# Decoder layer: V projections of the second batch row in the attention prologue, and the mixer's first loads issued during the FFN weight preparation

A Trainium2 kernel in raw Bass, reviewed for correctness before it was run.

## The reference

~~~python
import numpy as np
import jax
import jax.numpy as jnp
def _softmax(x, axis=-1):
    return jax.nn.softmax(x, axis=axis)
def _gelu(x):
    return jax.nn.gelu(x, approximate=True)
def _silu(x):
    return jax.nn.silu(x)
def _sigmoid(x):
    return jax.nn.sigmoid(x)
def _layernorm(x, axis=-1, eps=1e-05):
    m = jnp.mean(x, axis=axis, keepdims=True)
    v = jnp.var(x, axis=axis, keepdims=True)
    return (x - m) / jnp.sqrt(v + eps)
def _scatter_add(tgt, idx, src, axis=0):
    return tgt.at[idx].add(src)
def _segment_sum(src, seg, n):
    return jax.ops.segment_sum(src, seg, n)
kernel_name = 'mk_decoder_preln_d1_seqx_r4_e0f460'
def setup_inputs(seed: int=0):
    np.random.seed(seed)
    _w = jnp.asarray
    def _rec_inputs():
        import jax
        import jax.numpy as jnp
        _rk = jax.random.key(seed)
        x = 0.0003765 + 1 * jax.random.normal(jax.random.fold_in(_rk, 1), (16, 256, 512), jnp.float32)
        _lenS = 256 - jax.random.randint(jax.random.fold_in(_rk, 7), (16,), 0, max(1, 256 // 4) + 1, jnp.int32)
        _lenS2 = 256 - jax.random.randint(jax.random.fold_in(_rk, 8), (16,), 0, max(1, 256 // 4) + 1, jnp.int32)
        _ctx_2048P = jax.random.normal(jax.random.fold_in(_rk, 11), (16, 16, 512), jnp.float32)
        _ctx_2048c = jax.random.dirichlet(jax.random.fold_in(_rk, 511), 0.3 * jnp.ones((16,), jnp.float32), (16, 256))
        _ctx_2048t = jnp.einsum('bsk,bkd->bsd', _ctx_2048c, _ctx_2048P)
        _ctx_2048t = _ctx_2048t * jax.lax.rsqrt(jnp.mean(jnp.square(_ctx_2048t)) + 1e-12) * 0.953939
        ctx_2048 = -0.000292821 + 1.00034 * (_ctx_2048t + 0.3 * jax.random.normal(jax.random.fold_in(_rk, 611), (16, 256, 512), jnp.float32))
        return (x, ctx_2048)
    x, ctx_2048 = _rec_inputs()
    def _L0_attn_setup():
        import jax, jax.numpy as jnp
        import numpy as np
        B, S, D = (2, 512, 512)
        H = 16
        HD = D // H
        SCALE = 1.0 / HD ** 0.5
        key = jax.random.key(seed)
        ks = jax.random.split(key, 9)
        std = 0.02
        return {'x': jax.random.normal(ks[0], (B, S, D), dtype=jnp.float32), 'q_w': jax.random.normal(ks[1], (D, D), dtype=jnp.float32) * std, 'q_b': jax.random.normal(ks[2], (D,), dtype=jnp.float32) * std, 'k_w': jax.random.normal(ks[3], (D, D), dtype=jnp.float32) * std, 'k_b': jax.random.normal(ks[4], (D,), dtype=jnp.float32) * std, 'v_w': jax.random.normal(ks[5], (D, D), dtype=jnp.float32) * std, 'v_b': jax.random.normal(ks[6], (D,), dtype=jnp.float32) * std, 'o_w': jax.random.normal(ks[7], (D, D), dtype=jnp.float32) * std, 'o_b': jax.random.normal(ks[8], (D,), dtype=jnp.float32) * std}
    _L0_attn_all = _L0_attn_setup()
    _L0_attn_in = {k: v for k, v in _L0_attn_all.items() if k in ('q_w', 'q_b', 'k_w', 'k_b', 'v_w', 'v_b', 'o_w', 'o_b')}
    del _L0_attn_all
    def _L0_xattn_setup():
        import jax, jax.numpy as jnp
        import numpy as np
        key = jax.random.key(seed)
        k1, k2, k3, k4, k5 = jax.random.split(key, 5)
        B, D_MODEL, L = (2, 256, 512)
        HEAD_DIM = 8
        H = D_MODEL // HEAD_DIM
        return {'k': jax.random.normal(k1, (B, D_MODEL, L), dtype=jnp.float32), 'v': jax.random.normal(k2, (B, D_MODEL, L), dtype=jnp.float32), 'q': jax.random.normal(k3, (B, D_MODEL, L), dtype=jnp.float32), 'ssm_kernel': jax.random.normal(k4, (H, L), dtype=jnp.float32), 'D': jax.random.normal(k5, (H,), dtype=jnp.float32), 'head_dim': HEAD_DIM}
    _L0_xattn_all = _L0_xattn_setup()
    _L0_xattn_in = {k: v for k, v in _L0_xattn_all.items() if k in ('ssm_kernel', 'D')}
    del _L0_xattn_all
    def _L0_ffn_setup():
        import jax, jax.numpy as jnp
        import numpy as np
        QMAX = 127.0
        EPS = 1e-08
        def _quant_dequant(v, axis):
            scale = jnp.max(jnp.abs(v), axis=axis, keepdims=True) / QMAX
            scale = jnp.maximum(scale, EPS)
            q = jnp.clip(jnp.round(v / scale), -QMAX, QMAX)
            return q * scale
        def _ste(v, axis):
            return v + jax.lax.stop_gradient(_quant_dequant(v, axis) - v)
        key = jax.random.key(seed)
        k1, k2, k3 = jax.random.split(key, 3)
        H, I = (512, 1408)
        x = jax.random.normal(k1, (4, 512, H), dtype=jnp.float32)
        w_gate_up = jax.random.normal(k2, (2 * I, H), dtype=jnp.float32) * H ** (-0.5)
        w_down = jax.random.normal(k3, (H, I), dtype=jnp.float32) * I ** (-0.5)
        return {'x': x, 'w_gate_up': w_gate_up, 'w_down': w_down}
    _L0_ffn_all = _L0_ffn_setup()
    _L0_ffn_in = {k: v for k, v in _L0_ffn_all.items() if k in ('w_gate_up', 'w_down')}
    del _L0_ffn_all
    return {'x': x, 'ctx_2048': ctx_2048, 'L0_attn_q_w': _L0_attn_in['q_w'], 'L0_attn_q_b': _L0_attn_in['q_b'], 'L0_attn_k_w': _L0_attn_in['k_w'], 'L0_attn_k_b': _L0_attn_in['k_b'], 'L0_attn_v_w': _L0_attn_in['v_w'], 'L0_attn_v_b': _L0_attn_in['v_b'], 'L0_attn_o_w': _L0_attn_in['o_w'], 'L0_attn_o_b': _L0_attn_in['o_b'], 'L0_xattn_ssm_kernel': _L0_xattn_in['ssm_kernel'], 'L0_xattn_D': _L0_xattn_in['D'], 'L0_ffn_w_gate_up': _L0_ffn_in['w_gate_up'], 'L0_ffn_w_down': _L0_ffn_in['w_down']}
def reference(x, ctx_2048, L0_attn_q_w, L0_attn_q_b, L0_attn_k_w, L0_attn_k_b, L0_attn_v_w, L0_attn_v_b, L0_attn_o_w, L0_attn_o_b, L0_xattn_ssm_kernel, L0_xattn_D, L0_ffn_w_gate_up, L0_ffn_w_down):
    import jax
    import jax.numpy as jnp
    def _L0_attn_ref(x, q_w, q_b, k_w, k_b, v_w, v_b, o_w, o_b):
        import jax, jax.numpy as jnp
        import numpy as np
        B, S, D = (2, 512, 512)
        H = 16
        HD = D // H
        SCALE = 1.0 / HD ** 0.5
        b, s, _ = x.shape
        dtype = x.dtype
        q = (x @ q_w.T + q_b).reshape(b, s, H, HD).transpose(0, 2, 1, 3)
        k = (x @ k_w.T + k_b).reshape(b, s, H, HD).transpose(0, 2, 1, 3)
        v = (x @ v_w.T + v_b).reshape(b, s, H, HD).transpose(0, 2, 1, 3)
        scores = jnp.einsum('bhqd,bhkd->bhqk', q, k) * SCALE
        causal = jnp.triu(jnp.ones((s, s), dtype=bool), k=1)
        scores = jnp.where(causal[None, None], -jnp.inf, scores)
        attn = jax.nn.softmax(scores.astype(jnp.float32), axis=-1).astype(dtype)
        out = jnp.einsum('bhqk,bhkd->bhqd', attn, v)
        out = out.transpose(0, 2, 1, 3).reshape(b, s, H * HD)
        return out @ o_w.T + o_b
    def _L0_xattn_ref(k, v, q, ssm_kernel, D, head_dim):
        import jax, jax.numpy as jnp
        import numpy as np
        B, HD, L = k.shape
        H = HD // head_dim
        fft_size = 2 * L
        k_ = k.reshape(B, H, head_dim, L)
        v_ = v.reshape(B, H, head_dim, L)
        q_ = q.reshape(B, H, head_dim, L)
        kv = jnp.einsum('bhil,bhjl->bijhl', k_, v_)
        kv_f = jnp.fft.rfft(kv, n=fft_size)
        kernel_f = jnp.fft.rfft(ssm_kernel, n=fft_size)
        y = jnp.fft.irfft(kv_f * kernel_f, n=fft_size)[..., :L]
        out = y + kv * D[None, None, None, :, None]
        out = jnp.einsum('bijhl,bhil->bjhl', out, q_)
        out = jnp.transpose(out, (0, 2, 1, 3)).reshape(B, H * head_dim, L)
        return out.astype(k.dtype)
    def _L0_ffn_ref(x, w_gate_up, w_down):
        import jax, jax.numpy as jnp
        import numpy as np
        QMAX = 127.0
        EPS = 1e-08
        def _quant_dequant(v, axis):
            scale = jnp.max(jnp.abs(v), axis=axis, keepdims=True) / QMAX
            scale = jnp.maximum(scale, EPS)
            q = jnp.clip(jnp.round(v / scale), -QMAX, QMAX)
            return q * scale
        def _ste(v, axis):
            return v + jax.lax.stop_gradient(_quant_dequant(v, axis) - v)
        I = w_down.shape[1]
        xq = _ste(x, axis=-1)
        w1q = _ste(w_gate_up, axis=-1)
        gate_up = jnp.einsum('bsh,oh->bso', xq, w1q)
        gate, up = (gate_up[..., :I], gate_up[..., I:])
        h = jax.nn.silu(gate) * up
        hq = _ste(h, axis=-1)
        w2q = _ste(w_down, axis=-1)
        return jnp.einsum('bsi,oi->bso', hq, w2q)
    x = x + _L0_attn_ref(_layernorm(x, axis=-1), L0_attn_q_w, L0_attn_q_b, L0_attn_k_w, L0_attn_k_b, L0_attn_v_w, L0_attn_v_b, L0_attn_o_w, L0_attn_o_b)
    x = x + _L0_xattn_ref(ctx_2048, ctx_2048, _layernorm(x, axis=-1), L0_xattn_ssm_kernel, L0_xattn_D, 8)
    x = x + _L0_ffn_ref(_layernorm(x, axis=-1), L0_ffn_w_gate_up, L0_ffn_w_down)
    return x
_drawn_inputs = setup_inputs
def setup_inputs(seed=0):
    import zlib
    import numpy as np
    out = dict(_drawn_inputs(seed))
    spreads = {}
    factors = {'L0_attn_q_w': 8.0,
     'L0_attn_q_b': 8.0,
     'L0_attn_k_w': 8.0,
     'L0_attn_k_b': 8.0,
     'L0_attn_v_b': 3.356,
     'L0_ffn_w_gate_up': 5.226,
     'L0_ffn_w_down': 5.201}
    for name, (base, spread) in spreads.items():
        noise = np.random.default_rng([zlib.crc32(name.encode()), seed]).standard_normal(out[name].shape)
        drawn = base * np.exp(spread * noise) if base else spread * noise
        out[name] = jnp.asarray(drawn.astype(out[name].dtype))
    for name, factor in factors.items():
        out[name] = (out[name] * factor).astype(out[name].dtype)
    return out
~~~

## The kernel before

This version passed the check below.

Parts that the change does not touch are left out, as marked.

~~~python
from contextlib import ExitStack
import concourse.bass as bass
from concourse import mybir
F32 = mybir.dt.float32
F32R = mybir.dt.float32r
F16 = mybir.dt.float16
BF16 = mybir.dt.bfloat16
ALU = mybir.AluOpType
ACT = mybir.ActivationFunctionType
AX_X = mybir.AxisListType.X
P = 128
B, S, D = 16, 256, 512
TT, DT = S // P, D // P
H, HD = 16, 32
HPT = P // HD
SCALE = 1.0 / HD ** 0.5
EPS_LN = 1e-5
PCOL = 3 * P
VW = HD + 1
VP = HD + 2
NH, HJ = 32, 8
LT = D // P
HB = 8
PAIRS = HJ * (HJ + 1) // 2
WRAP = HJ + HJ // 2
I_FF = 1408
CH = [(0, 512), (512, 512), (1024, 384)]
IT = I_FF // P
QMAX, EPS_Q = 127.0, 1e-8
MAGIC = 1.5 * 2.0 ** 23
def reached(eng, sem, value):
    if not isinstance(value, int) or value > 0:
        eng.wait_ge(sem, value)
def alone(eng, sem):
    eng.wait_ge(sem, 1)
ROUND = [("QK", 0, 1, 0, 1), ("QK", 1, 1, 2, 3), ("QK", 2, 1, 4, 5), ("QK", 3, 1, 6, 7), ("A", 0, -1, 8, 8), ("V", 0, 1, 8, 9),
         ("A", 1, -1, 10, 10), ("V", 1, 1, 10, 11), ("X", 0, 2, 12, 12), ("X", 1, 2, 13, 13),
         ("O", 0, -1, 13, 14), ("O", 1, -1, 14, 15)]
G = 3
JOBS0 = ([("X", m, 0, 0, 0) for m in range(TT)] + [("QK", m, 0, 0, 0) for m in range(DT)]
         + [("V", m, 0, 0, 0) for m in range(TT)] + [("X", m, 1, 0, 0) for m in range(TT)])
JOBS_END = [("A", 0, -1, 0, 0), ("A", 1, -1, 0, 0), ("O", 0, -1, 0, 0), ("O", 1, -1, 0, 0)]
LOOP0, LOOP1 = 2, B - 2
def round_jobs(i):
    return [j for j in ROUND if not isinstance(i, int) or 0 <= i + j[2] < B]
def count_before(i, size):
    if isinstance(i, int):
        return size(JOBS0) + sum(size(round_jobs(k)) for k in range(i))
    return i * size(ROUND) + (count_before(LOOP0, size) - LOOP0 * size(ROUND))
def jobs_before(i):
    return count_before(i, len)
def hi_before(i):
    return count_before(i, lambda jobs: sum(j[0] != "O" for j in jobs))
def first_bank(i):
    return jobs_before(i if isinstance(i, int) else LOOP0) % G
def x_before(i):
    n_o = 2 if not isinstance(i, int) or i > 1 else 0
    return jobs_before(i) - n_o
def decoder(nc, x, ctxr, kerpad, dvec, wqT, wkT, wvT, woT, bq, bk, bv, bo, w1, w2, eye, anti, mask, out):
    x1d = nc.dram_tensor("x_after_attention", (B, S, D), F32, kind="Internal").ap()
    with ExitStack() as top:
        eye_f = top.enter_context(nc.sbuf_tensor("eye_f", [P, P], F32))
        eye_b = top.enter_context(nc.sbuf_tensor("eye_b", [P, P], BF16))
        w_raw = [top.enter_context(nc.sbuf_tensor(f"w_raw{p}", [P, DT, D], F32)) for p in range(2)]
        ahead_in = top.enter_context(nc.semaphore("ahead_in"))
# ... lines 66 to 69 left out
def attention(nc, ctx, x, wqT, wkT, wvT, woT, bq, bk, bv, bo, w1, eye, mask, x1d, eye_f, eye_b, w_raw, ahead_in):
    sb = lambda n, s, d: ctx.enter_context(nc.sbuf_tensor(n, s, d))
    ps = lambda n, s, d: ctx.enter_context(nc.psum_tensor(n, s, d))
    sem = lambda n: ctx.enter_context(nc.semaphore(n))
# ... lines 74 to 144 left out
    SMALLS = [(bq_raw[:], bq), (bk_s[:], bk), (mask_f[:], mask), (bv_b[:], bv.broadcast_to([P, D])), (bo_b[:], bo.broadcast_to([P, D]))]
    SMALL = len(SMALLS)
# ... lines 147 to 152 left out
    with nc.Block() as block:
        @block.sync
        def _(sp):
            def load(i):
                alone(sp, started)
                reached(sp, xn_done, i * TT)
                sp.dma_start(x_in[:], x[bass.ds(i, 1)].rearrange("a (t p) d -> p (a t) d", p=P)).then_inc(x_loaded, 16)
            def load_weights(n, w):
                reached(sp, w_split, n - 1)
                sp.dma_start(raw[n], w.rearrange("(t p) o -> p t o", p=P)).then_inc(w_in[n], 16)
            def stack(i, p, before):
                alone(sp, started)
                sp.wait_ge(g_free, before)
                for dst, src in stack_parts(p):
                    sp.dma_start(dst, src).then_inc(stacked, 16)
            def residual(i):
                sp.dma_start(x_res[:], x[bass.ds(i, 1)].rearrange("a (t p) d -> p (a t) d", p=P)).then_inc(res_loaded, 16)
            def store(i, done):
                alone(sp, started)
                sp.wait_ge(g_free, done)
                sp.dma_start(x1d[bass.ds(i, 1)].rearrange("a (t p) d -> p (a t) d", p=P), x_out[:]).then_inc(x_stored, 16)
            sp.sem_inc(started, 1)
            load(0)
# ... lines 176 to 194 left out
            for g in range(2):
                sp.dma_start(w_raw[g][:], w1[g * DT * P:(g + 1) * DT * P].rearrange("(t p) d -> p t d", p=P)).then_inc(ahead_in, 16)
            with sp.Fori(LOOP0, LOOP1 - 1, 2) as i:
                body(i, 0)
# ... lines 199 to 202 left out
            sp.wait_ge(x_stored, 16 * B)
            sp.wait_ge(ahead_in, 32)
        @block.gpsimd
        def _(pool):
# ... lines 207 to 246 left out
        def _(pe):
# ... lines 248 to 257 left out
            def job(i, p, n, k, jobs, step, bank, x_done):
# ... lines 259 to 271 left out
                if name == "QK":
                    q = (p + off) % 2
                    if step == s0 and m == 0:
                        pe.wait_ge(g_free, x_done)
                    both = [(0, 0), (1, 1)] if s0 == s1 else [(step - s0, step - s0)]
                    for w, side in both:
# ... lines 278 to 288 left out
                if name == "O":
                    if step == s0:
                        a = max(a for a, j in enumerate(jobs[:k]) if j[0] == "A" and j[1] == m)
                        pe.wait_ge(g_free, n - k + a + 1)
                    mm = split3(bank[:], lambda t: (aT_hi[:, m, t, :], aT_lo[:, m, t, :]),
                                lambda t: (w_hi[3][:, t, :], w_lo[3][:, t, :]), *share(step, s0, s1))
# ... lines 295 to 308 left out
                    mm = nc.tensor.transpose(t_ps[h % 2][:, c * P:(c + 1) * P], prob[h % 2][:, c * P:(c + 1) * P], eye_f[:])
                mm.then_inc(t_full, 1)
            def values(hn, h, gn, p):
                pe.wait_ge(plo_done, hn + 1)
                if h % HPT == 0:
                    reached(pe, att_done, gn)
                bank = o_ps
                for q, tiles in ((0, ((0, 0),)), (1, ((0, 1), (1, 2)))):
                    dst = bank[:, (q * HPT + h % HPT) * VW:(q * HPT + h % HPT + 1) * VW]
                    for kt, c in tiles:
                        ph, pl = pT_hi[h % 2][:, c * P:(c + 1) * P], pT_lo[h % 2][:, c * P:(c + 1) * P]
                        last = kt == q
                        nc.tensor.matmul(dst, ph, v_hi[p][:, kt, h, 0:VW], start=kt == 0, stop=False)
                        nc.tensor.matmul(dst, ph, v_lo[p][:, kt, h, 0:VW], start=False, stop=False)
                        mm = nc.tensor.matmul(dst, pl, v_hi[p][:, kt, h, 0:VW], start=False, stop=last)
                mm.then_inc(pv_done, 1)
            pe.wait_ge(eye_in, 16)
            for k, j in enumerate(JOBS0):
                if j[0] in ("QK", "V") and j[1] == 0:
                    pe.wait_ge(w_split, 2 if j[0] == "QK" else 3)
                job(0, 0, k, k, JOBS0, 0, g_ps[k % G], TT)
            pe.wait_ge(w_split, 4)
            pe.wait_ge(small_done, 1)
            def body(i, p):
                jobs, n0, bank0 = round_jobs(i), jobs_before(i), first_bank(i)
                first = isinstance(i, int) and i == 0
                pe.wait_ge(stacked, (i + 1) * (24 * 16))
                for s in range(H):
                    hn = i * H + s
                    scores(hn, s, p)
                    if s >= 2 or not first:
                        turn(hn - 2, (s - 2) % H)
                    for k, j in enumerate(jobs):
                        if j[3] <= s <= j[4]:
                            job(i, p, n0 + k, k, jobs, s, g_ps[(bank0 + k) % G], x_before(i))
                    if s == 3:
                        pe.wait_ge(g_free, n0 - 2)
                        if first:
                            pe.wait_ge(ones_set, 4)
# ... lines 348 to 365 left out
        def _(act):
# ... lines 367 to 395 left out
            def weights_high(n):
                act.wait_ge(*((wq_scaled, 1) if n == 0 else (w_in[n], 16)))
                nc.scalar.copy(w_hi[n][:], raw[n]).then_inc(w_hi_done, 1)
            act.dma_start(eye_f[:], eye).then_inc(eye_in, 16)
            for dst, src in SMALLS:
                act.dma_start(dst, src).then_inc(small_in, 16)
# ... lines 402 to 437 left out
        def _(dve):
            def low(i, p, n, job, bank, h):
                name, m, off, _, _ = job
                q = (p + off) % 2
                if name == "O":
                    dve.wait_ge(g_full, n + 1)
                    dve.wait_ge(res_biased, i + off + 1)
                    reached(dve, x_stored, (i + off) * 16)
                    nc.vector.tensor_tensor(x_out[:, m, :], bank[:], x_res[:, m, :], ALU.add).then_inc(g_free, 1)
                    return
                dve.wait_ge(g_hi, h + 1)
# ... lines 449 to 459 left out
                if name == "V":
                    ins = nc.vector.tensor_tensor(v_lo[q][:, m, :, 0:HD], bank[:].rearrange("p (h c) -> p h c", h=H),
                                                  v_hi[q][:, m, :, 0:HD], ALU.subtract)
                ins.then_inc(g_free, 1)
            def row_stats(i):
                dve.wait_ge(x_loaded, 16 * (i + 1))
# ... lines 466 to 548 left out
            n0, h0 = jobs_before(B), hi_before(B)
            for k, j in enumerate(JOBS_END):
                low(B, 0, n0 + k, j, g_ps[(n0 + k) % G], h0 + his(JOBS_END, k))
def mixer(nc, ctx, x1d, ctxr, kerpad, dvec, w1, w2, anti, out, eye_f, eye_b, w_raw, ahead_in):
    sb = lambda n, s, d: ctx.enter_context(nc.sbuf_tensor(n, s, d))
    ps = lambda n, s, d: ctx.enter_context(nc.psum_tensor(n, s, d))
    sem = lambda n: ctx.enter_context(nc.semaphore(n))
    OT1, OT2 = w1.shape[0] // P, w2.shape[0] // P
    w1T = sb("w1T", [P, DT, 2 * I_FF], BF16)
    w2T = sb("w2T", [P, IT, D], BF16)
    s1_b = sb("s1_b", [P, 2 * I_FF], F32)
    s2_b = sb("s2_b", [P, D], F32)
    anti_s = sb("anti_s", [P, P], F32)
    d_b = sb("d_b", [P, NH], F32)
    half_neg2 = sb("half_neg2", [P, 1], F32)
    minus_one = sb("minus_one", [P, 1], F32)
    least = sb("least", [P, 1], F32)
    eps2 = sb("eps2", [P, 1], F32)
    ffn_weights(nc, w1, w2, dvec, anti, w1T, w2T, s1_b, s2_b, anti_s, d_b, half_neg2, minus_one, least, eps2, eye_f, eye_b, w_raw, ahead_in, OT1, OT2)
    tokens = lambda t, h, half: t[half * HB:(half + 1) * HB, bass.ds(h * HJ, HJ), :].rearrange("b i d -> i b d")
    x_ln = [sb(f"x_ln{p}", [P, D], F32) for p in range(2)]
    x_r = sb("x_r", [P, D], F32)
    c_in = [sb(f"c_in{p}", [P, LT * 2, WRAP * HB], F32) for p in range(2)]
    toep = [sb(f"toep{p}", [P, D], F32) for p in range(2)]
    kv = [sb(f"kv{p}", [P, LT * 2, PAIRS * HB], F32) for p in range(2)]
    st2, mv2, var2, rstd2 = sb("st2", [P, 6], F32), sb("mv2", [P, 2], F32), sb("var2", [P, 1], F32), sb("rstd2", [P, 1], F32)
    neg2, shift2 = sb("neg2", [P, 1], F32), sb("shift2", [P, 1], F32)
    x_q = sb("x_q", [P, D], F32)
    qT = [sb(f"qT{p}", [P, LT, 2, WRAP * HB], F32) for p in range(2)]
    prod = [sb(f"prod{p}", [P, 2, HJ * HJ * HB], F32) for p in range(2)]
    tree4 = sb("tree4", [P, 2, 4 * HJ * HB], F32)
    tree2 = sb("tree2", [P, 2, 2 * HJ * HB], F32)
    yT = [sb(f"yT{p}", [P, LT, P], F32) for p in range(2)]
    x2 = [sb(f"x2_{p}", [P, D], F32) for p in range(2)]
    st3, mv3, var3, rstd3 = sb("st3", [P, 6], F32), sb("mv3", [P, 2], F32), sb("var3", [P, 1], F32), sb("rstd3", [P, 1], F32)
    neg_mean = sb("neg_mean", [P, 1], F32)
    x_c = sb("x_c", [P, D], F32)
    x_t = sb("x_t", [P, D], F32)
    x_i = sb("x_i", [P, D], BF16)
    amax, vmax, v_rec, x_mul = (sb(n, [P, 1], F32) for n in ("amax", "vmax", "v_rec", "x_mul"))
    sx = [sb(f"sx{p}", [P, 1], F32) for p in range(2)]
    xiT = sb("xiT", [P, DT, P], BF16)
    gate = sb("gate", [P, I_FF], F32)
    silu = sb("silu", [P, I_FF], F32)
    up = sb("up", [P, I_FF], F32)
    hid = sb("hid", [P, I_FF], F32)
    hid_t = sb("hid_t", [P, I_FF], F32)
    hid_i = sb("hid_i", [P, I_FF], BF16)
    hiT = sb("hiT", [P, IT, P], BF16)
    hmax3 = sb("hmax3", [P, len(CH)], F32)
    sh3 = [sb(f"sh{c}", [P, 1], F32) for c in range(len(CH))]
    sh = sh3[-1]
    sh_rec, sh_inv = sb("sh_rec", [P, 1], F32), sb("sh_inv", [P, 1], F32)
    x2_held = sb("x2_held", [P, D], F32)
    down = sb("down", [P, D], F32)
    y_out = sb("y_out", [P, D], F32)
    y_ps = [ps(f"y_ps{p}", [P, 2, 512], F32) for p in range(2)]
    f_ps = [ps(f"f_ps{p}", [P, 512], F32) for p in range(2)]
    a_ps = ps("a_ps", [P, 512], F32)
    b_ps = ps("b_ps", [P, 1024], BF16)
    TURN = [(f_ps[1][:].bitcast(BF16), 8, IT - 8), (b_ps[:], 0, 8)]
    started = sem("started")
    ln_loaded, ctx_loaded, toep_loaded = ([sem(f"{n}{p}") for p in range(2)] for n in ("ln_loaded", "ctx_loaded", "toep_loaded"))
    res_in = sem("res_in")
    st2_done, mv2_done, var2_done, rstd2_done, xq_done = (sem(n) for n in ("st2_done", "mv2_done", "var2_done", "rstd2_done", "xq_done"))
    neg2_done, shift2_done, square_done = sem("neg2_done"), sem("shift2_done"), sem("square_done")
    kv_done, toep_done = sem("kv_done"), sem("toep_done")
    qt_full, qt_done = sem("qt_full"), sem("qt_done")
    y_full, prod_done = sem("y_full"), sem("prod_done")
    t4_done, t2_done, yT_done = sem("t4_done"), sem("t2_done"), sem("yT_done")
    yt_full, x2_done, hold_done = sem("yt_full"), sem("x2_done"), sem("hold_done")
    st3_done, mv3_done, var3_done, rstd3_done = (sem(n) for n in ("st3_done", "mv3_done", "var3_done", "rstd3_done"))
    nm_done, xc_done, amax_done, vmax_done, vrec_done, sx_done, xmul_done, xt_done, xi_done = (
        sem(n) for n in ("nm_done", "xc_done", "amax_done", "vmax_done", "vrec_done", "sx_done", "xmul_done", "xt_done", "xi_done"))
    xi_full, xiT_done = sem("xi_full"), sem("xiT_done")
    f_full, gate_done, silu_done, up_done, hid_done = (sem(n) for n in ("f_full", "gate_done", "silu_done", "up_done", "hid_done"))
    hmax3_done, sh_done, shr_done, shi_done = (
        sem(n) for n in ("hmax3_done", "sh_done", "shr_done", "shi_done"))
    ht_done, hi_done, hi_full, hiT_done = sem("ht_done"), sem("hi_done"), sem("hi_full"), sem("hiT_done")
    d_full, down_done, out_done, out_stored = sem("d_full"), sem("down_done"), sem("out_done"), sem("out_stored")
    def rounds(eng, body):
        for r in range(4):
            body(r, r % 2)
        with eng.Fori(4, NH - 3, 2) as r:
            body(r, 0, loop=True)
            body(r + 1, 1, loop=True)
        for r in range(NH - 2, NH + 3):
            body(r, r % 2)
    live = lambda h, loop: loop or (isinstance(h, int) and 0 <= h < NH)
    with nc.Block() as block:
        @block.sync
        def _(sp):
            def load_prep(h, p):
                alone(sp, started)
                reached(sp, xq_done, h - 1)
                for half in range(2):
                    sp.dma_start(x_ln[p][half * 64:half * 64 + 64, :], tokens(x1d, h, half)).then_inc(ln_loaded[p], 16)
                alone(sp, started)
                reached(sp, kv_done, h - 1)
                reached(sp, square_done, h - 1)
                sp.dma_start(c_in[p][:], ctxr[bass.ds(h, 1)].rearrange("h p m c -> p (h m) c")).then_inc(ctx_loaded[p], 16)
            def load_toep(h, p):
                alone(sp, started)
                reached(sp, y_full, (h - 1) * LT)
                sp.dma_start(toep[p][:], kerpad[bass.ds(h, 1)].rearrange("h p f -> p (h f)")).then_inc(toep_loaded[p], 16)
            def load_res(h):
                alone(sp, started)
                reached(sp, x2_done, h)
                for half in range(2):
                    sp.dma_start(x_r[half * 64:half * 64 + 64, :], tokens(x1d, h, half)).then_inc(res_in, 16)
            sp.sem_inc(started, 1)
            load_prep(0, 0)
            load_toep(0, 0)
            load_prep(1, 1)
            load_res(0)
            def body(r, p, loop=False):
                if live(r + 1, loop):
                    load_toep(r + 1, 1 - p)
                if live(r + 2, loop):
                    load_prep(r + 2, p)
                if live(r, loop) and not (isinstance(r, int) and r == 0):
                    load_res(r)
                if live(r - 3, loop):
                    alone(sp, started)
                    sp.wait_ge(out_done, r - 2)
                    for half in range(2):
                        sp.dma_start(tokens(out, r - 3, half), y_out[half * 64:half * 64 + 64, :]).then_inc(out_stored, 16)
            rounds(sp, body)
            sp.wait_ge(out_stored, 32 * NH)
        @block.tensor
        def _(pe):
            def conv(h, p, lt, halves=(0, 1)):
                if lt == 0:
                    pe.wait_ge(kv_done, h + 1)
                    pe.wait_ge(square_done, h + 1)
                    pe.wait_ge(toep_done, h + 1)
                if halves[0] == 0:
                    reached(pe, prod_done, h * LT + lt - 1)
                for half in halves:
                    for mt in range(lt + 1):
                        mm = nc.tensor.matmul(y_ps[lt % 2][:, half, 0:PAIRS * HB], toep[p][:, (lt - mt) * P:(lt - mt + 1) * P],
                                              kv[p][:, 2 * mt + half, :], start=mt == 0, stop=mt == lt)
                if halves[-1] == 1:
                    mm.then_inc(y_full, 1)
            def queries(h):
                pe.wait_ge(xq_done, h + 1)
                reached(pe, x2_done, h - 1)
                reached(pe, down_done, h - 3)
                for t in range(LT):
                    mm = nc.tensor.transpose(a_ps[:, t * P:(t + 1) * P], x_q[:, t * P:(t + 1) * P], eye_f[:])
                mm.then_inc(qt_full, 1)
            def mixed(h, p):
                pe.wait_ge(yT_done, (h + 1) * LT)
                reached(pe, down_done, h - 2)
                pe.wait_ge(qt_done, h + 2 if not (isinstance(h, int) and h == NH - 1) else NH)
                for t in range(LT):
                    mm = nc.tensor.transpose(a_ps[:, t * P:(t + 1) * P], yT[p][:, t, :], eye_f[:])
                mm.then_inc(yt_full, 1)
            def hidden_turned(h, part):
                if part == 0:
                    pe.wait_ge(hi_done, h * 3 + 3)
                    pe.wait_ge(up_done, h * 3 + 3)
                else:
                    pe.wait_ge(xiT_done, min(h + 2, NH) if isinstance(h, int) else h + 2)
                bank, t0, n = TURN[part]
                for k in range(n):
                    mm = nc.tensor.transpose(bank[:, k * P:(k + 1) * P], hid_i[:, (t0 + k) * P:(t0 + k + 1) * P], eye_b[:])
                mm.then_inc(hi_full, 1)
            def tokens_turned(h):
                pe.wait_ge(xi_done, h + 1)
                reached(pe, hiT_done, h * 2 - 2)
                for t in range(DT):
                    mm = nc.tensor.transpose(b_ps[:, t * P:(t + 1) * P], x_i[:, t * P:(t + 1) * P], eye_b[:])
                mm.then_inc(xi_full, 1)
            def gate_up(h, c, sides=(0, 1)):
                at, w = CH[c]
                if c == 0 and sides[0] == 0:
                    pe.wait_ge(xiT_done, h + 1)
                for side, free in ((side, (gate_done, up_done)[side]) for side in sides):
                    reached(pe, free, h * 3 + c)
                    if c == 0 and side == 1:
                        reached(pe, hiT_done, h * 2 - 1)
                    for t in range(DT):
                        mm = nc.tensor.matmul(f_ps[side][:, 0:w], xiT[:, t, :], w1T[:, t, side * I_FF + at:side * I_FF + at + w],
                                              start=t == 0, stop=t == DT - 1)
                    mm.then_inc(f_full, 1)
            def project_down(h, part):
                pe.wait_ge(hiT_done, h * 2 + part + 1)
                t0, n = TURN[part][1:]
                if part == 0:
                    pe.wait_ge(x2_done, min(h + 3, NH) if isinstance(h, int) else h + 3)
                    reached(pe, down_done, h)
                for t in range(t0, t0 + n):
                    mm = nc.tensor.matmul(a_ps[:], hiT[:, t, :], w2T[:, t, :], start=t == TURN[0][1], stop=t == 7)
                if part == 1:
                    mm.then_inc(d_full, 1)
            queries(0)
            def body(r, p, loop=False):
# ... lines 747 to 778 left out
        def _(act):
            def normalise(h, p):
                act.wait_ge(shift2_done, h + 1)
                reached(act, qt_full, h)
                nc.scalar.activation(x_q[:], x_ln[p][:], ACT.Identity, bias=shift2[:, 0:1], scale=rstd2[:, 0:1]).then_inc(xq_done, 1)
            def squares(h, p):
                act.wait_ge(ctx_loaded[p], 8 * (h + 2 - p))
                reached(act, y_full, (h - 1) * LT)
                nc.scalar.activation(kv[p][:, :, 0:HJ * HB], c_in[p][:, :, 0:HJ * HB], ACT.Square).then_inc(square_done, 1)
            def center(h, p):
                act.wait_ge(nm_done, h + 1)
                nc.scalar.activation(x_c[:], x2[p][:], ACT.Identity, bias=neg_mean[:, 0:1]).then_inc(xc_done, 1)
            def round_tokens(h):
                act.wait_ge(xmul_done, h + 1)
                nc.scalar.activation(x_t[:], x_c[:], ACT.Copy, bias=MAGIC, scale=x_mul[:, 0:1]).then_inc(xt_done, 1)
                act.wait_ge(xt_done, h + 1)
                reached(act, xi_full, h)
                nc.scalar.activation(x_i[:], x_t[:], ACT.Copy, bias=-MAGIC).then_inc(xi_done, 1)
            def round_hidden(h):
                def scaled(c):
                    at, w = CH[c]
                    if c == 0:
                        act.wait_ge(shi_done, h + 1)
                    nc.scalar.activation(hid_t[:, at:at + w], hid[:, at:at + w], ACT.Copy, bias=MAGIC,
                                         scale=sh_inv[:, 0:1]).then_inc(ht_done, 1)
                def whole(c):
                    at, w = CH[c]
                    act.wait_ge(ht_done, h * 3 + c + 1)
                    reached(act, hi_full, h * 2 - 1 if c == 2 else h * 2)
                    nc.scalar.activation(hid_i[:, at:at + w], hid_t[:, at:at + w], ACT.Copy, bias=-MAGIC).then_inc(hi_done, 1)
# ... lines 809 to 933 left out
        def _(dve):
# ... lines 935 to 946 left out
            def prepare(h, p):
# ... lines 948 to 955 left out
                nc.vector.scalar_tensor_tensor(out=toep[p][:, 0:P], in0=anti_s[:], scalar=d_b[:, bass.ds(h, 1)],
                                               in1=toep[p][:, 0:P], op0=ALU.mult, op1=ALU.add).then_inc(toep_done, 1)
            def shifted(tile, n, d0, nd):
                w = HJ * HB
# ... lines 960 to 963 left out
            def products(h, p, lt):
                dve.wait_ge(y_full, h * LT + lt + 1)
                if lt == 0:
                    dve.wait_ge(qt_done, h + 1)
                reached(dve, t4_done, h * LT + lt - 1)
                w = HJ * HB
# ... lines 970 to 980 left out
                nc.vector.tensor_tensor(o_slots[:, :, 32:60:9, :], y5.rearrange("p a (i b) -> p a i b", b=HB),
                                        q[:, :, w // 2:w].rearrange("p a (i b) -> p a i b", b=HB), ALU.mult)
                nc.vector.tensor_tensor(o[:, :, 60 * HB:], y5, q[:, :, 0:w // 2], ALU.mult).then_inc(prod_done, 1)
            def hidden_max(h, c):
                at, w = CH[c]
                dve.wait_ge(hid_done, h * 3 + c + 1)
                nc.vector.tensor_reduce(hmax3[:, c:c + 1], hid[:, at:at + w], AX_X, ALU.max,
                                        apply_absolute_value=True).then_inc(hmax3_done, 1)
            def hidden_most(h, p, c):
                dve.wait_ge(hmax3_done, 3 * h + c + 1)
                reached(dve, sh_done, 3 * h + c)
                so_far = least if c == 0 else sh3[c - 1]
                nc.vector.scalar_tensor_tensor(out=sh3[c][:], in0=hmax3[:, c:c + 1], scalar=sx[p][:, 0:1], in1=so_far[:],
                                               op0=ALU.mult, op1=ALU.max).then_inc(sh_done, 1)
            def hidden_scale(h, p):
                dve.wait_ge(sh_done, 3 * (h + 1))
                nc.vector.reciprocal(sh_rec[:], sh[:]).then_inc(shr_done, 1)
                dve.wait_ge(shr_done, h + 1)
                nc.vector.tensor_scalar(sh_inv[:], sx[p][:], sh_rec[:, 0:1], QMAX, ALU.mult, ALU.mult).then_inc(shi_done, 1)
            def second_residual(h, p):
                dve.wait_ge(yt_full, h + 1)
                dve.wait_ge(res_in, 32 * (h + 1))
                reached(dve, hold_done, h - 1)
                nc.vector.tensor_tensor(x2[p][:], a_ps[:], x_r[:], ALU.add).then_inc(x2_done, 1)
            def token_max(h):
                dve.wait_ge(xc_done, h + 1)
                nc.vector.tensor_reduce(amax[:], x_c[:], AX_X, ALU.max, apply_absolute_value=True).then_inc(amax_done, 1)
            def token_most(h):
                dve.wait_ge(amax_done, h + 1)
                dve.wait_ge(rstd3_done, h + 1)
                nc.vector.scalar_tensor_tensor(out=vmax[:], in0=amax[:], scalar=rstd3[:, 0:1], in1=least[:],
                                               op0=ALU.mult, op1=ALU.max).then_inc(vmax_done, 1)
            def token_scale(h, p):
                dve.wait_ge(vmax_done, h + 1)
                nc.vector.reciprocal(v_rec[:], vmax[:]).then_inc(vrec_done, 1)
                nc.vector.tensor_scalar(sx[p][:], vmax[:], 1.0 / QMAX, None, ALU.mult).then_inc(sx_done, 1)
                dve.wait_ge(vrec_done, h + 1)
                nc.vector.tensor_scalar(x_mul[:], rstd3[:], v_rec[:, 0:1], QMAX, ALU.mult, ALU.mult).then_inc(xmul_done, 1)
            def down_scaled(h):
                dve.wait_ge(d_full, h + 1)
                reached(dve, out_done, h)
                nc.vector.scalar_tensor_tensor(out=down[:], in0=a_ps[:], scalar=sh[:, 0:1], in1=s2_b[:],
                                               op0=ALU.mult, op1=ALU.mult).then_inc(down_done, 1)
            def gates_scaled(h, c):
                at, w = CH[c]
                dve.wait_ge(f_full, h * 6 + 2 * c + 1)
                reached(dve, silu_done, h * 3 + c - 2)
                nc.vector.tensor_tensor(gate[:, at:at + w], f_ps[0][:, 0:w], s1_b[:, at:at + w], ALU.mult).then_inc(gate_done, 1)
            def ups_scaled(h, c):
                at, w = CH[c]
                dve.wait_ge(f_full, h * 6 + 2 * c + 2)
                reached(dve, hid_done, h * 3 + c - 2)
                nc.vector.tensor_tensor(up[:, at:at + w], f_ps[1][:, 0:w], s1_b[:, I_FF + at:I_FF + at + w],
                                        ALU.mult).then_inc(up_done, 1)
            ln_stats(0, 0)
            aggregate(0, st2, st2_done, mv2, mv2_done)
            prepare(0, 0)
            def body(r, p, loop=False):
# ... lines 1039 to 1053 left out
                if live(r - 1, loop):
                    dve.wait_ge(x2_done, r)
                    stats(x2[1 - p], st3, st3_done)
                if ffn_live:
# ... lines 1058 to 1072 left out
                    ups_scaled(r - 2, 2)
                if live(r - 1, loop):
                    token_scale(r - 1, 1 - p)
                if ffn_live:
                    hidden_max(r - 2, 1)
                if live(r + 1, loop):
                    prepare(r + 1, 1 - p)
                if ffn_live:
                    hidden_most(r - 2, p, 1)
                if conv_live:
                    products(r, p, 2)
                if ffn_live:
                    hidden_max(r - 2, 2)
                    hidden_most(r - 2, p, 2)
                    hidden_scale(r - 2, p)
                if conv_live:
                    products(r, p, 3)
            rounds(dve, body)
def ffn_weights(nc, w1, w2, dvec, anti, w1T, w2T, s1_b, s2_b, anti_s, d_b, half_neg2, minus_one, least, eps2, eye_f, eye_b, w_raw, ahead_in, OT1, OT2):
    with ExitStack() as ctx:
        sb = lambda n, s, d: ctx.enter_context(nc.sbuf_tensor(n, s, d))
        ps = lambda n, s, d: ctx.enter_context(nc.psum_tensor(n, s, d))
        sem = lambda n: ctx.enter_context(nc.semaphore(n))
        n_all, n_ahead = OT1 + OT2, 2 * DT
        units = [(n, 2) for n in range(0, OT1, 2)] + [(n, 1) for n in range(OT1, n_all)]
        is1 = lambda u: units[u][0] < OT1
        pieces = [(u, b, nb) for u in range(len(units)) for b, nb in (((0, 8),) if is1(u) else ((0, 8), (8, IT - 8)))]
        first_piece = [min(k for k, q in enumerate(pieces) if q[0] == u) for u in range(len(units))] + [len(pieces)]
        loads = [(n_ahead, 2), (n_ahead + 2, 4), (n_ahead + 6, OT1 - n_ahead - 6), (OT1, 2), (OT1 + 2, OT2 - 2)]
        raw1 = sb("raw1", [P, OT1 - n_ahead, D], F32)
        raw2 = sb("raw2", [P, OT2, I_FF], F32)
        rows = [sb(f"rows{p}", [P, I_FF], F32) for p in range(2)]
        ints = [sb(f"ints{p}", [P, I_FF], BF16) for p in range(2)]
        ones = sb("ones", [P, P], F32)
        diag = [sb(f"diag{p}", [P, 2 * P], F32) for p in range(2)]
        wmax, scale, inv = (sb(n, [P, n_all], F32) for n in ("wmax", "scale", "inv"))
        turn_ps = [ps(f"turn_ps{p}", [P, 1024], BF16) for p in range(4)]
# ... lines 1110 to 1112 left out
        max_done, scale_done, inv_done = sem("wmax_done"), sem("wscale_done"), sem("winv_done")
        row_done, int_done, turned, taken = sem("wrow_done"), sem("wint_done"), sem("wturned"), sem("wtaken")
        diag_done, spread, spread_out = sem("diag_done"), sem("spread"), sem("spread_out")
        width = lambda u: 2 * D if is1(u) else I_FF
        def raw(n, k=1):
            if n < n_ahead:
                return w_raw[n // DT][:, n % DT:n % DT + k, :]
            if n < OT1:
                return raw1[:, n - n_ahead:n - n_ahead + k, :]
            return raw2[:, n - OT1:n - OT1 + k, :]
        with nc.Block() as block:
            @block.sync
            def _(sp):
                for g, (n, k) in enumerate(loads):
                    src, n0 = (w1, n) if n < OT1 else (w2, n - OT1)
                    sp.dma_start(raw(n, k), src[n0 * P:(n0 + k) * P].rearrange("(t p) d -> p t d", p=P)).then_inc(loaded[g], 16)
                sp.dma_start(anti_s[:], anti).then_inc(small, 16)
                sp.dma_start(d_b[:], dvec.broadcast_to([P, NH])).then_inc(small, 16)
                sp.wait_ge(small, 32)
            @block.gpsimd
            def _(pool):
                nc.gpsimd.memset(ones[:], 1.0).then_inc(ones_set, 1)
                nc.gpsimd.memset(half_neg2[:], -0.5)
                nc.gpsimd.memset(minus_one[:], -1.0)
                nc.gpsimd.memset(least[:], QMAX * EPS_Q)
                nc.gpsimd.memset(eps2[:], EPS_LN)
                for u, (n, k) in enumerate(units):
                    pool.wait_ge(scale_done, u + 1)
                    reached(pool, spread, u - 1)
                    for c in range(k):
                        ins = nc.gpsimd.tensor_scalar(diag[u % 2][:, c * P:(c + 1) * P], eye_f[:], scale[:, n + c:n + c + 1], None, ALU.mult)
                    ins.then_inc(diag_done, 1)
            @block.vector
            def _(dve):
                def take(u):
                    n = units[u][0]
                    for q in range(first_piece[u], first_piece[u + 1]):
# ... lines 1150 to 1214 left out
def kernel(**inputs):
# ... lines 1216 to 1219 left out
    T = lambda w: np.ascontiguousarray(w.T)
# ... lines 1221 to 1238 left out
    args = [nc.dram_tensor(n, v.shape, mybir.dt.from_np(v.dtype), kind="ExternalInput").ap() for n, v in arrays.items()]
    out = nc.dram_tensor("out_0", (B, S, D), F32, kind="ExternalOutput").ap()
# ... lines 1241 to 1244 left out
~~~

## The change

The change shortens two start-up stretches. In attention, the V projection of batch row 1 moves from round 0 into the prologue list `JOBS0`, so round 0 carries only QK and X work; the job, bank and semaphore arithmetic follows from the lists. In the mixer, the buffers and semaphores of the first token, context, Toeplitz and residual loads are created before `ffn_weights`. The sync engine then issues those loads inside that phase, and they land while the weights are quantised.

~~~diff
--- before.py
+++ after.py
@@ -37,13 +37,14 @@
          ("A", 1, -1, 10, 10), ("V", 1, 1, 10, 11), ("X", 0, 2, 12, 12), ("X", 1, 2, 13, 13),
          ("O", 0, -1, 13, 14), ("O", 1, -1, 14, 15)]
 G = 3
 JOBS0 = ([("X", m, 0, 0, 0) for m in range(TT)] + [("QK", m, 0, 0, 0) for m in range(DT)]
-         + [("V", m, 0, 0, 0) for m in range(TT)] + [("X", m, 1, 0, 0) for m in range(TT)])
+         + [("V", m, 0, 0, 0) for m in range(TT)] + [("X", m, 1, 0, 0) for m in range(TT)]
+         + [("V", m, 1, 0, 0) for m in range(TT)])
 JOBS_END = [("A", 0, -1, 0, 0), ("A", 1, -1, 0, 0), ("O", 0, -1, 0, 0), ("O", 1, -1, 0, 0)]
 LOOP0, LOOP1 = 2, B - 2
 def round_jobs(i):
-    return [j for j in ROUND if not isinstance(i, int) or 0 <= i + j[2] < B]
+    return [j for j in ROUND if not isinstance(i, int) or 0 <= i + j[2] < B and (i, j[0]) != (0, "V")]
 def count_before(i, size):
     if isinstance(i, int):
         return size(JOBS0) + sum(size(round_jobs(k)) for k in range(i))
     return i * size(ROUND) + (count_before(LOOP0, size) - LOOP0 * size(ROUND))
@@ -323,10 +324,12 @@
                         mm = nc.tensor.matmul(dst, pl, v_hi[p][:, kt, h, 0:VW], start=False, stop=last)
                 mm.then_inc(pv_done, 1)
             pe.wait_ge(eye_in, 16)
             for k, j in enumerate(JOBS0):
-                if j[0] in ("QK", "V") and j[1] == 0:
+                if j[0] in ("QK", "V") and j[1] == j[2] == 0:
                     pe.wait_ge(w_split, 2 if j[0] == "QK" else 3)
+                if j == ("V", 0, 1, 0, 0):
+                    pe.wait_ge(g_free, k)
                 job(0, 0, k, k, JOBS0, 0, g_ps[k % G], TT)
             pe.wait_ge(w_split, 4)
             pe.wait_ge(small_done, 1)
             def body(i, p):
@@ -563,14 +566,57 @@
     half_neg2 = sb("half_neg2", [P, 1], F32)
     minus_one = sb("minus_one", [P, 1], F32)
     least = sb("least", [P, 1], F32)
     eps2 = sb("eps2", [P, 1], F32)
-    ffn_weights(nc, w1, w2, dvec, anti, w1T, w2T, s1_b, s2_b, anti_s, d_b, half_neg2, minus_one, least, eps2, eye_f, eye_b, w_raw, ahead_in, OT1, OT2)
     tokens = lambda t, h, half: t[half * HB:(half + 1) * HB, bass.ds(h * HJ, HJ), :].rearrange("b i d -> i b d")
     x_ln = [sb(f"x_ln{p}", [P, D], F32) for p in range(2)]
     x_r = sb("x_r", [P, D], F32)
     c_in = [sb(f"c_in{p}", [P, LT * 2, WRAP * HB], F32) for p in range(2)]
     toep = [sb(f"toep{p}", [P, D], F32) for p in range(2)]
+    started = sem("started")
+    ln_loaded, ctx_loaded, toep_loaded = ([sem(f"{n}{p}") for p in range(2)] for n in ("ln_loaded", "ctx_loaded", "toep_loaded"))
+    res_in = sem("res_in")
+    st2_done, mv2_done, var2_done, rstd2_done, xq_done = (sem(n) for n in ("st2_done", "mv2_done", "var2_done", "rstd2_done", "xq_done"))
+    neg2_done, shift2_done, square_done = sem("neg2_done"), sem("shift2_done"), sem("square_done")
+    kv_done, toep_done = sem("kv_done"), sem("toep_done")
+    qt_full, qt_done = sem("qt_full"), sem("qt_done")
+    y_full, prod_done = sem("y_full"), sem("prod_done")
+    t4_done, t2_done, yT_done = sem("t4_done"), sem("t2_done"), sem("yT_done")
+    yt_full, x2_done, hold_done = sem("yt_full"), sem("x2_done"), sem("hold_done")
+    st3_done, mv3_done, var3_done, rstd3_done = (sem(n) for n in ("st3_done", "mv3_done", "var3_done", "rstd3_done"))
+    nm_done, xc_done, amax_done, vmax_done, vrec_done, sx_done, xmul_done, xt_done, xi_done = (
+        sem(n) for n in ("nm_done", "xc_done", "amax_done", "vmax_done", "vrec_done", "sx_done", "xmul_done", "xt_done", "xi_done"))
+    xi_full, xiT_done = sem("xi_full"), sem("xiT_done")
+    f_full, gate_done, silu_done, up_done, hid_done = (sem(n) for n in ("f_full", "gate_done", "silu_done", "up_done", "hid_done"))
+    hmax3_done, sh_done, shr_done, shi_done = (
+        sem(n) for n in ("hmax3_done", "sh_done", "shr_done", "shi_done"))
+    ht_done, hi_done, hi_full, hiT_done = sem("ht_done"), sem("hi_done"), sem("hi_full"), sem("hiT_done")
+    d_full, down_done, out_done, out_stored = sem("d_full"), sem("down_done"), sem("out_done"), sem("out_stored")
+    def load_prep(sp, h, p):
+        alone(sp, started)
+        reached(sp, xq_done, h - 1)
+        for half in range(2):
+            sp.dma_start(x_ln[p][half * 64:half * 64 + 64, :], tokens(x1d, h, half)).then_inc(ln_loaded[p], 16)
+        alone(sp, started)
+        reached(sp, kv_done, h - 1)
+        reached(sp, square_done, h - 1)
+        sp.dma_start(c_in[p][:], ctxr[bass.ds(h, 1)].rearrange("h p m c -> p (h m) c")).then_inc(ctx_loaded[p], 16)
+    def load_toep(sp, h, p):
+        alone(sp, started)
+        reached(sp, y_full, (h - 1) * LT)
+        sp.dma_start(toep[p][:], kerpad[bass.ds(h, 1)].rearrange("h p f -> p (h f)")).then_inc(toep_loaded[p], 16)
+    def load_res(sp, h):
+        alone(sp, started)
+        reached(sp, x2_done, h)
+        for half in range(2):
+            sp.dma_start(x_r[half * 64:half * 64 + 64, :], tokens(x1d, h, half)).then_inc(res_in, 16)
+    def first_loads(sp):
+        sp.sem_inc(started, 1)
+        load_prep(sp, 0, 0)
+        load_toep(sp, 0, 0)
+        load_prep(sp, 1, 1)
+        load_res(sp, 0)
+    ffn_weights(nc, w1, w2, dvec, anti, w1T, w2T, s1_b, s2_b, anti_s, d_b, half_neg2, minus_one, least, eps2, eye_f, eye_b, w_raw, ahead_in, OT1, OT2, first_loads)
     kv = [sb(f"kv{p}", [P, LT * 2, PAIRS * HB], F32) for p in range(2)]
     st2, mv2, var2, rstd2 = sb("st2", [P, 6], F32), sb("mv2", [P, 2], F32), sb("var2", [P, 1], F32), sb("rstd2", [P, 1], F32)
     neg2, shift2 = sb("neg2", [P, 1], F32), sb("shift2", [P, 1], F32)
     x_q = sb("x_q", [P, D], F32)
@@ -606,27 +652,8 @@
     f_ps = [ps(f"f_ps{p}", [P, 512], F32) for p in range(2)]
     a_ps = ps("a_ps", [P, 512], F32)
     b_ps = ps("b_ps", [P, 1024], BF16)
     TURN = [(f_ps[1][:].bitcast(BF16), 8, IT - 8), (b_ps[:], 0, 8)]
-    started = sem("started")
-    ln_loaded, ctx_loaded, toep_loaded = ([sem(f"{n}{p}") for p in range(2)] for n in ("ln_loaded", "ctx_loaded", "toep_loaded"))
-    res_in = sem("res_in")
-    st2_done, mv2_done, var2_done, rstd2_done, xq_done = (sem(n) for n in ("st2_done", "mv2_done", "var2_done", "rstd2_done", "xq_done"))
-    neg2_done, shift2_done, square_done = sem("neg2_done"), sem("shift2_done"), sem("square_done")
-    kv_done, toep_done = sem("kv_done"), sem("toep_done")
-    qt_full, qt_done = sem("qt_full"), sem("qt_done")
-    y_full, prod_done = sem("y_full"), sem("prod_done")
-    t4_done, t2_done, yT_done = sem("t4_done"), sem("t2_done"), sem("yT_done")
-    yt_full, x2_done, hold_done = sem("yt_full"), sem("x2_done"), sem("hold_done")
-    st3_done, mv3_done, var3_done, rstd3_done = (sem(n) for n in ("st3_done", "mv3_done", "var3_done", "rstd3_done"))
-    nm_done, xc_done, amax_done, vmax_done, vrec_done, sx_done, xmul_done, xt_done, xi_done = (
-        sem(n) for n in ("nm_done", "xc_done", "amax_done", "vmax_done", "vrec_done", "sx_done", "xmul_done", "xt_done", "xi_done"))
-    xi_full, xiT_done = sem("xi_full"), sem("xiT_done")
-    f_full, gate_done, silu_done, up_done, hid_done = (sem(n) for n in ("f_full", "gate_done", "silu_done", "up_done", "hid_done"))
-    hmax3_done, sh_done, shr_done, shi_done = (
-        sem(n) for n in ("hmax3_done", "sh_done", "shr_done", "shi_done"))
-    ht_done, hi_done, hi_full, hiT_done = sem("ht_done"), sem("hi_done"), sem("hi_full"), sem("hiT_done")
-    d_full, down_done, out_done, out_stored = sem("d_full"), sem("down_done"), sem("out_done"), sem("out_stored")
     def rounds(eng, body):
         for r in range(4):
             body(r, r % 2)
         with eng.Fori(4, NH - 3, 2) as r:
@@ -637,38 +664,15 @@
     live = lambda h, loop: loop or (isinstance(h, int) and 0 <= h < NH)
     with nc.Block() as block:
         @block.sync
         def _(sp):
-            def load_prep(h, p):
-                alone(sp, started)
-                reached(sp, xq_done, h - 1)
-                for half in range(2):
-                    sp.dma_start(x_ln[p][half * 64:half * 64 + 64, :], tokens(x1d, h, half)).then_inc(ln_loaded[p], 16)
-                alone(sp, started)
-                reached(sp, kv_done, h - 1)
-                reached(sp, square_done, h - 1)
-                sp.dma_start(c_in[p][:], ctxr[bass.ds(h, 1)].rearrange("h p m c -> p (h m) c")).then_inc(ctx_loaded[p], 16)
-            def load_toep(h, p):
-                alone(sp, started)
-                reached(sp, y_full, (h - 1) * LT)
-                sp.dma_start(toep[p][:], kerpad[bass.ds(h, 1)].rearrange("h p f -> p (h f)")).then_inc(toep_loaded[p], 16)
-            def load_res(h):
-                alone(sp, started)
-                reached(sp, x2_done, h)
-                for half in range(2):
-                    sp.dma_start(x_r[half * 64:half * 64 + 64, :], tokens(x1d, h, half)).then_inc(res_in, 16)
-            sp.sem_inc(started, 1)
-            load_prep(0, 0)
-            load_toep(0, 0)
-            load_prep(1, 1)
-            load_res(0)
             def body(r, p, loop=False):
                 if live(r + 1, loop):
-                    load_toep(r + 1, 1 - p)
+                    load_toep(sp, r + 1, 1 - p)
                 if live(r + 2, loop):
-                    load_prep(r + 2, p)
+                    load_prep(sp, r + 2, p)
                 if live(r, loop) and not (isinstance(r, int) and r == 0):
-                    load_res(r)
+                    load_res(sp, r)
                 if live(r - 3, loop):
                     alone(sp, started)
                     sp.wait_ge(out_done, r - 2)
                     for half in range(2):
@@ -1087,9 +1091,9 @@
                     hidden_scale(r - 2, p)
                 if conv_live:
                     products(r, p, 3)
             rounds(dve, body)
-def ffn_weights(nc, w1, w2, dvec, anti, w1T, w2T, s1_b, s2_b, anti_s, d_b, half_neg2, minus_one, least, eps2, eye_f, eye_b, w_raw, ahead_in, OT1, OT2):
+def ffn_weights(nc, w1, w2, dvec, anti, w1T, w2T, s1_b, s2_b, anti_s, d_b, half_neg2, minus_one, least, eps2, eye_f, eye_b, w_raw, ahead_in, OT1, OT2, first_loads):
     with ExitStack() as ctx:
         sb = lambda n, s, d: ctx.enter_context(nc.sbuf_tensor(n, s, d))
         ps = lambda n, s, d: ctx.enter_context(nc.psum_tensor(n, s, d))
         sem = lambda n: ctx.enter_context(nc.semaphore(n))
@@ -1127,8 +1131,9 @@
                     src, n0 = (w1, n) if n < OT1 else (w2, n - OT1)
                     sp.dma_start(raw(n, k), src[n0 * P:(n0 + k) * P].rearrange("(t p) d -> p t d", p=P)).then_inc(loaded[g], 16)
                 sp.dma_start(anti_s[:], anti).then_inc(small, 16)
                 sp.dma_start(d_b[:], dvec.broadcast_to([P, NH])).then_inc(small, 16)
+                first_loads(sp)
                 sp.wait_ge(small, 32)
             @block.gpsimd
             def _(pool):
                 nc.gpsimd.memset(ones[:], 1.0).then_inc(ones_set, 1)
~~~

## The check

The check is the build for the chip, then a run in the instruction-level simulator with its race detector on. The run must end, and the outputs must be finite and agree with the reference within bounds. The ways it can end:

A. it passes
B. a data race: two accesses to the same memory (SBUF, PSUM or DRAM) that nothing orders, a PSUM bank conflict among them
C. a semaphore race: a wait that different increments can meet, or an increment or clear that is not ordered with a wait and can change what the wait sees
D. deadlock or hang: instructions wait on each other for ever, whether the build finds the cycle, the simulator stops, or the run times out
E. NaN or inf turns up in an output or on the way
F. wrong values: finite, but they differ from the reference by more than the check allows
G. a read of memory that was never written or still holds another tile's data, or an access out of bounds
H. the build refuses the kernel: no space, an operand or instruction that the hardware rules do not allow, or a check of the builder such as low-precision accumulation
I. the chip stops the program with an error

## The review, before the run

**Job counts.** `JOBS0` grows from 10 to 12 jobs and `round_jobs(0)` shrinks from 8 to 6. In the new filter `and` binds tighter than `or`, so a symbolic `i` still gets the whole `ROUND`. `jobs_before(0)` is now 12. `jobs_before(1)` stays 18 and `jobs_before(2)` stays 30, so the symbolic form stays `12*i + 6`. `hi_before` gives 12, 18 and 28, where the last two are unchanged. Every loop wait therefore keeps its old value.

**PSUM banks.** The prologue uses `g_ps[k % G]`. Round 0 starts at job 12 with `first_bank(0) = 0`, and round 1 at job 18 with bank 0. The bank remains the job number modulo 3 throughout, so a reuse wait by job number stays aligned.

**V of row 1 reading the transposed x.** X of row 1 is jobs 8 and 9, and the first new V job is `k = 10`. The tensor engine runs `pe.wait_ge(g_free, k)`, that is 10. `low` raises `g_free` in order, and for X and V only after `g_hi`. Ten therefore means both halves of both X tiles are written. Job 11 follows in order. The V weights were already awaited with `w_split` 3 at V of row 0; `j[1] == j[2] == 0` only skips a repeated wait.

**V buffers.** `q = (0 + 1) % 2` selects set 1, which the tensor engine does not read before round 1. Round 0 waits at `s == 3` for `n0 - 2 = 10`, which covers V of row 0 at jobs 6 and 7. Round 1 waits for 16, which covers jobs 10 and 11. The projections write columns `0:HD`. The ones columns lie outside that range, and the prologue already wrote set 0 in this way.

**QK of round 0.** `x_before(0)` is now 12 instead of 10. It also waits for the two new V evacuations, and these depend on nothing in round 0. X of row 2 comes at step 12 of round 0, after QK of row 1 in tensor-engine order.

**Mixer loads.** `first_loads` passes -1, 0 or -4 to `reached`, so it emits no wait except on `started`, which is raised first. No engine that is absent from this block is needed. `x1d` is complete because attention ends its sync stream with `sp.wait_ge(x_stored, 16 * B)`.

The loads may be in flight when the weight block ends. Their semaphores belong to the mixer's context and the consumers wait on them there. The Trainium skill's DMA page says that the full completion count means the data has landed. The body starts at `load_toep(r + 1, ...)` and skips `load_res(0)`, so no load is issued twice.

**SBUF overlap and space.** `x_ln`, `x_r`, `c_in` and `toep` (16,384 bytes per partition) now exist before the weight phase's scratch, so neither overlays the other. Later tensors such as `kv` reuse only the scratch. The sum during the weight phase is about 17,152 + 47,760 + 16,384 + 70,968 = 152,264 bytes. The skill's SBUF page gives about 208 KiB usable. The mixer's total is unchanged.

**Semaphores.** About 60 mixer semaphores now coexist with about 20 of the weight phase, below the 256 on the core, of which some are reserved. The names shown do not clash. `ln_loaded` takes two increments of 16 per use as before, and `res_in` is gated by `x2_done`.

**Python scope.** `tokens`, `LT`, `kerpad`, `ctxr` and every semaphore used are bound before `first_loads` runs. The three loaders now take `sp` at every call shown.

**Numerics.** The same products are formed in the same order within each job.

**Least trusted place.** The scalar and vector prologues that consume `JOBS0` are not shown. A slice such as the last `TT` jobs, or a weight split tied to every V job with `m == 0`, would hang or race with the longer list. The visible code derives its counts from the lists, and the tensor engine's own condition was adapted, which speaks against such a leftover. The second doubt is semaphores that hold values across a block end. `ahead_in` is already created outside the attention block and passed on to the weight phase.

Chances: A 79%, B 4%, C 4%, D 7%, E 1%, F 1%, G 2%, H 2%, I 0%.

Forecast: A

## The result

The version passed the check.

## Which parts matter

Each of these was run through the same check:

- the change without its part at lines 45 to 329 (from `return [j for j in ROUND if not isinstance(i, int) or 0 <= i + j[2] < `) of the kernel before: failed with a data race ("RaceCondition: Single-core race (core 0) / READ(xT_hi1) without proper synchronization with prior op WRITE(xT_hi1) which is Activation instruction #25, but this READ is only synchronized with Activation instructions through #24. / Prior Instruction I-3710 : ACT TensorCopy wait:S[g_full]>=9 out=[dt.float32r@xT_hi1_set:[[1024, 128], [256, 4], [1, 128]]] in=[dt.float32@g_ps2_set:[[512, 128], [1, 512]]]  update:S[g_hi]++1")
- the change without its part at lines 641 to 670 (from `def load_prep(h, p):`) of the kernel before: failed with a data race ("RaceCondition: Single-core race (core 0) / WRITE(x_ln0) without proper synchronization with prior op WRITE(x_ln0) that updates ln_loaded0 to 16, but this WRITE only waited on ln_loaded0 >= 0. Both are SDMA packets (numbered per (queue, engine) ring, over the whole run, in the order their producers registered them): prior is packets on HWDGE queue of SP (qSPDynamicHW) engines 0,1,2,3,4,5,6,7 (#445 on engine 0); current is packets on HWDGE queue of SP (qSPDynamicHW) engines 0,1,2,3,4,5,6,7 (#454 on engine 0): same ring (engine 0), but no packet from #445 u")

## Why

**V of row 1 in the attention prologue.** In the new `JOBS0` the two X jobs of row 1 are numbers 8 and 9, and the two V jobs of row 1 are numbers 10 and 11. V on the tensor engine reads the transposed x that the X evacuations write. Those writes are ordered by `if j == ("V", 0, 1, 0, 0): pe.wait_ge(g_free, k)`, with `k` equal to 10. Jobs release `g_free` in job order, and for an X or V job `low` first runs `dve.wait_ge(g_hi, h + 1)`. A count of 10 therefore covers both X tiles, high and low parts. Job 11 follows in program order.

The first run with a part left out points to this wait as needed. That part held the `round_jobs` filter and the prologue conditions. The race reported is a read of `xT_hi1` against the write that waits `g_full>=9` from `g_ps2`. That is job 8, since 8 % 3 is 2. The read was covered only up to the Activation instruction just before it. This fits an order inherited from bank reuse: job 10 uses bank 1, last held by job 7, so freeing that bank says nothing about job 8. The bank wait itself is among the lines left out, so this last step is inferred.

**Job and bank numbers.** The filter `(i, j[0]) != (0, "V")` takes the two V jobs out of round 0. `jobs_before(0)` is 12, and rounds 1 and 2 still start at 18 and 30, as before the change. The symbolic form stays `12*i + 6`, and banks still follow the job number modulo 3. Without the filter V of row 1 would run twice, and round 1 would start at 20. No run isolates the filter, because the run above dropped it together with the wait and stopped at the earlier race.

**The V buffers.** The new jobs write set 1. Round 0 reads set 0, and round 1 waits at `s == 3` for `n0 - 2`, which is 16. That covers jobs 10 and 11.

**Loads moved, not copied.** `first_loads(sp)` issues the first loads, and the mixer's sync block no longer does. With the old definitions and calls kept, the second run failed on two writes of `x_ln0`, the later having "only waited on ln_loaded0 >= 0". So the end of the weight block did not order the first load for the second. The load semaphores carry its completion, and some of the consumers that are shown wait on them directly, for example `dve.wait_ge(res_in, 32 * (h + 1))`.

**Buffers that outlive the weight phase.** `x_ln`, `x_r`, `c_in`, `toep` and their semaphores are created in the mixer's context before `ffn_weights` opens its own. Its scratch therefore cannot overlay them. Created after the call, as before, their names would have been unbound when `first_loads` ran (not run). The tensors visible in that phase come to 152,264 bytes per partition, inside the roughly 208 KiB that the Trainium skill's page "SBUF — State Buffer" gives as usable.

**The source of the loads.** `x1d` is read only after `sp.wait_ge(x_stored, 16 * B)` at the end of attention's sync stream. The same engine issues the reads later.

**Not settled.** The scalar and vector prologues that consume `JOBS0` are left out. The pass shows that they handle the longer list, without showing the lines.

## On a chip

The pass does not show that either start-up stretch gets shorter; nothing shown measures that on a chip. For the loads still in flight when the weight block ends, the Trainium skill's page "DMA: Bandwidth & Descriptors" says that only the full completion count means the data has landed. The visible `res_in` wait asks for the sum of both halves, while the waits on `ln_loaded` and `toep_loaded` are among the lines left out.

## The review in hindsight

The forecast was right. The deciding step was numbering the prologue: "X of row 1 is jobs 8 and 9, and the first new V job is `k = 10`", followed by the argument that a `g_free` of 10 covers both halves of both X tiles. The first run with a part left out failed on exactly that edge, at job 8.

The check that "no load is issued twice" was the other useful one, since the second run failed on the repeated load. The statement that the loads "may be in flight when the weight block ends" agrees with that run's message.

One gap is real though small. The review justified the new wait without asking what would order job 10 in its absence. Counting bank 1 back to job 7 would have suggested that bank reuse stops just before the X tiles. The place named as least trusted, the unseen consumers of `JOBS0`, held.

## What to carry to other kernels

When a job is moved earlier in a numbered schedule, find the wait that orders its inputs and count it. A wait for bank reuse need not reach past the bank's previous holder, which may come before the producer of the data. When loads are hoisted into an earlier block, remove the old issue, since a block's end need not complete a DMA in flight and a second load can then race with the first. Allocate the destinations in a context that outlives the earlier block, and let consumers wait for the full count on the load's own semaphore.
